# A change to a kernel

A Trainium2 kernel in raw Bass. Each change is traced through the code before it is run; then its result is given, and at the end why.

## The inputs

From the reference program:

~~~python
kernel_name = 'mk_cond_resid_d1_seqx_r4_f2d16c'
_drawn_inputs = setup_inputs
def setup_inputs(seed: int=0):
    np.random.seed(seed)
    _w = jnp.asarray
    def _rec_inputs():
        import jax
        import jax.numpy as jnp
        _rk = jax.random.key(seed)
        x = -0.000125 + 0.9999 * jax.random.normal(jax.random.fold_in(_rk, 1), (8, 512, 256), jnp.float32)
        _lenS = 512 - jax.random.randint(jax.random.fold_in(_rk, 7), (8,), 0, max(1, 512 // 4) + 1, jnp.int32)
        _lenS2 = 512 - jax.random.randint(jax.random.fold_in(_rk, 8), (8,), 0, max(1, 512 // 4) + 1, jnp.int32)
        cond_1024 = -0.00493535 + 1.00056 * jax.random.normal(jax.random.fold_in(_rk, 11), (8, 256), jnp.float32)
        return (x, cond_1024)
    x, cond_1024 = _rec_inputs()
    def _L0_cond_setup():
        import jax, jax.numpy as jnp
        import numpy as np
        INPUT_DIM = 256
        LATENT_DIM = 256
        key = jax.random.key(seed)
        ks = jax.random.split(key, 8)
        B, T = (64, 128)
        concat_dim = INPUT_DIM + LATENT_DIM
        s = lambda fan_in: 1.0 / np.sqrt(fan_in)
        return {'x': jax.random.normal(ks[0], (B, T, INPUT_DIM), dtype=jnp.float32), 'h0': jax.random.normal(ks[1], (B, LATENT_DIM), dtype=jnp.float32), 'w_W': jax.random.uniform(ks[2], (concat_dim, 2 * LATENT_DIM), jnp.float32, -s(concat_dim), s(concat_dim)), 'w_b': jax.random.uniform(ks[3], (2 * LATENT_DIM,), jnp.float32, -s(concat_dim), s(concat_dim)), 'wx_W': jax.random.uniform(ks[4], (INPUT_DIM, LATENT_DIM), jnp.float32, -s(INPUT_DIM), s(INPUT_DIM)), 'wx_b': jax.random.uniform(ks[5], (LATENT_DIM,), jnp.float32, -s(INPUT_DIM), s(INPUT_DIM)), 'wh_W': jax.random.uniform(ks[6], (LATENT_DIM, LATENT_DIM), jnp.float32, -s(LATENT_DIM), s(LATENT_DIM)), 'wh_b': jax.random.uniform(ks[7], (LATENT_DIM,), jnp.float32, -s(LATENT_DIM), s(LATENT_DIM))}
    _L0_cond_all = _L0_cond_setup()
    _L0_cond_in = {k: v for k, v in _L0_cond_all.items() if k in ('w_W', 'w_b', 'wx_W', 'wx_b', 'wh_W', 'wh_b')}
    del _L0_cond_all
    return {'x': x, 'cond_1024': cond_1024, 'L0_cond_w_W': _L0_cond_in['w_W'], 'L0_cond_w_b': _L0_cond_in['w_b'], 'L0_cond_wx_W': _L0_cond_in['wx_W'], 'L0_cond_wx_b': _L0_cond_in['wx_b'], 'L0_cond_wh_W': _L0_cond_in['wh_W'], 'L0_cond_wh_b': _L0_cond_in['wh_b']}
def setup_inputs(seed=0):
    import zlib
    import numpy as np
    out = dict(_drawn_inputs(seed))
    spreads = {}
    factors = {'L0_cond_w_b': 8.0, 'L0_cond_wh_b': 3.805}
    for name, (base, spread) in spreads.items():
        noise = np.random.default_rng([zlib.crc32(name.encode()), seed]).standard_normal(out[name].shape)
        drawn = base * np.exp(spread * noise) if base else spread * noise
        out[name] = jnp.asarray(drawn.astype(out[name].dtype))
    for name, factor in factors.items():
        out[name] = (out[name] * factor).astype(out[name].dtype)
    return out
~~~

## The kernel

This version passes the check below.

~~~python
import concourse.bass as bass
from concourse import mybir
from contextlib import ExitStack
def gated_recurrence(nc, x, h0, w_state, w_input, bias, out):
    fp32 = mybir.dt.float32
    bf16 = mybir.dt.bfloat16
    ALU = mybir.AluOpType
    ACT = mybir.ActivationFunctionType
    AX = mybir.AxisListType
    P = 128
    B = h0.shape[2]
    KC = h0.shape[1]
    G = KC * B
    T = x.shape[1] // G
    PARTS = 3
    GATES = w_state.shape[2] // (KC * P)
    R, Z, C = range(GATES)
    SLOTS = 4
    GROUP = 4
    BLOCK = 2 * GROUP
    NB = T // BLOCK
    HW = 3 * G + 4
    ctx = ExitStack()
    with ctx:
        def sb(name, shape, dt):
            return ctx.enter_context(nc.sbuf_tensor(name, shape, dt))
        def sem(name):
            return ctx.enter_context(nc.semaphore(name))
        X = sb("X", [P, NB + 1, BLOCK * G], fp32)
        xsplit = sb("xsplit", [P, 2, PARTS, GROUP * G], fp32)
        ws32 = sb("ws32", [P, KC, GATES * KC * P], fp32)
        wi32 = sb("wi32", [P, KC, GATES * KC * P], fp32)
        ws = sb("ws", [P, PARTS, KC, GATES * KC * P], bf16)
        wi = sb("wi", [P, PARTS, KC, GATES * KC * P], bf16)
        bias32 = sb("bias32", [P, (GATES + 1) * KC * P], fp32)
        bparts = sb("bparts", [P, PARTS, (GATES + 1) * KC * P], bf16)
        brows = sb("brows", [P, (GATES + 1) * KC * P], bf16)
        ones = sb("ones", [P, GROUP * B], bf16)
        hist = sb("hist", [P, 2, PARTS, HW], fp32)
        h0_sb = sb("h0_sb", [P, G], fp32)
        reset_row = sb("reset_row", [P, SLOTS * G], fp32)
        update_row = sb("update_row", [P, 3 * G], fp32)
        bank_r = [ctx.enter_context(nc.psum_tensor(f"bank_r{i}", [P, 512], fp32)) for i in range(2)]
        bank_z = [ctx.enter_context(nc.psum_tensor(f"bank_z{i}", [P, 512], fp32)) for i in range(2)]
        bank_c = [ctx.enter_context(nc.psum_tensor(f"bank_c{i}", [P, 512], fp32)) for i in range(2)]
        bank_m = ctx.enter_context(nc.psum_tensor("bank_m", [P, 512], fp32))
        bank_zs = ctx.enter_context(nc.psum_tensor("bank_zs", [P, 512], fp32))
        weights_in = [sem(f"weights_in{i}") for i in range(2)]
        small_in = sem("small_in")
        x_in = sem("x_in")
        bias_zeroed = sem("bias_zeroed")
        consts_ready = sem("consts_ready")
        split_act = sem("split_act")
        split_dve = sem("split_dve")
        weights_split = sem("weights_split")
        input_copied = sem("input_copied")
        input_mid = sem("input_mid")
        input_split = sem("input_split")
        state_ready = sem("state_ready")
        mid_ready = sem("mid_ready")
        low_ready = sem("low_ready")
        reset_summed = sem("reset_summed")
        hidden_summed = sem("hidden_summed")
        update_summed = sem("update_summed")
        reset_ready = sem("reset_ready")
        memory_ready = sem("memory_ready")
        update_reduced = sem("update_reduced")
        update_ready = sem("update_ready")
        candidate_ready = sem("candidate_ready")
        y_ready = sem("y_ready")
        y_out = sem("y_out")
        block = ctx.enter_context(nc.Block())
        def state(q, part=0):
            return hist[:, q, part, 2:2 + 3 * G:3]
        def upper(words):
            return words.bitcast(bf16)[:, 1::2]
        def state_upper(q, part):
            return hist[:, q, part, :].bitcast(bf16)[:, 5:5 + 6 * G:6]
        @block.sync
        def _(sp):
            sp.dma_start(ws32[:, :, :], w_state).then_inc(weights_in[0], 16)
            sp.dma_start(wi32[:, :, :], w_input).then_inc(weights_in[1], 16)
            for n in range(2):
                sp.dma_start(X[:, n * NB // 2:(n + 1) * NB // 2, :],
                             x[:, n * T * G // 2:(n + 1) * T * G // 2].rearrange("p (n c) -> p n c", c=BLOCK * G)
                             ).then_inc(x_in, 16)
            with sp.Fori(0, NB) as n:
                sp.wait_ge(y_ready, n * BLOCK + BLOCK)
                sp.dma_start(out[:, bass.ds(n * (BLOCK * G), BLOCK * G)],
                             X[:, bass.ds(n, 1), :].rearrange("p a c -> p (a c)")).then_inc(y_out, 16)
            sp.wait_ge(y_out, 16 * NB)
        @block.gpsimd
        def _(pool):
            nc.gpsimd.memset(bias32[:, :], 0.0).then_inc(bias_zeroed, 1)
            nc.gpsimd.memset(brows[:, :], 0.0).then_inc(consts_ready, 1)
            nc.gpsimd.memset(ones[:, :], 1.0).then_inc(consts_ready, 1)
            nc.gpsimd.memset(reset_row[:, :], 1.0).then_inc(bias_zeroed, 1)
            nc.gpsimd.memset(update_row[:, :], 0.0).then_inc(bias_zeroed, 1)
            pool.wait_ge(bias_zeroed, 3)
            nc.gpsimd.memset(reset_row[:, 0::SLOTS], 0.0).then_inc(consts_ready, 1)
            nc.gpsimd.memset(update_row[:, 1::3], -1.0).then_inc(consts_ready, 1)
            nc.gpsimd.memset(X[:, NB, :], 0.0).then_inc(consts_ready, 1)
        CONSTS = 5
        @block.scalar
        def _(act):
            act.dma_start(h0_sb[:, :], h0.rearrange("p k b -> p (k b)")).then_inc(small_in, 16)
            act.wait_ge(bias_zeroed, 1)
            for i in range(PARTS):
                act.dma_start(bias32[32 * i:32 * i + 1, :], bias).then_inc(small_in, 16)
            def first_part(parts, words, done):
                nc.scalar.activation(parts, words, ACT.Copy).then_inc(split_act, 1)
            act.wait_ge(small_in, 16 * (1 + PARTS))
            first_part(bparts[:, 0, :], bias32[:, :], 1)
            act.wait_ge(weights_in[0], 16)
            first_part(ws[:, 0], ws32[:, :, :], 2)
            act.wait_ge(weights_in[1], 16)
            first_part(wi[:, 0], wi32[:, :, :], 3)
            for i, (parts, words) in enumerate([(bparts[:, 1, :], bias32[:, :]), (ws[:, 1], ws32[:, :, :]),
                                                (wi[:, 1], wi32[:, :, :])]):
                act.wait_ge(split_dve, i + 1)
                nc.scalar.activation(parts, words, ACT.Copy).then_inc(split_act, 1)
            act.wait_ge(x_in, 32)
            for g in range(2):
                nc.scalar.activation(xsplit[:, g, 0, :], X[:, 0, g * GROUP * G:(g + 1) * GROUP * G],
                                     ACT.Copy).then_inc(input_copied, 1)
            act.wait_ge(consts_ready, CONSTS)
            with act.Fori(0, NB) as n:
                for s in range(BLOCK):
                    q, par = s % 2, s // GROUP
                    g = s // GROUP
                    if s % GROUP == 1:
                        nc.scalar.activation(
                            xsplit[:, g, 0, :],
                            X[:, bass.ds(n + 1, 1), g * GROUP * G:(g + 1) * GROUP * G].rearrange("p a c -> p (a c)"),
                            ACT.Copy).then_inc(input_copied, 1)
                    act.wait_ge(reset_summed, n * BLOCK + (s + 1))
                    nc.scalar.activation(reset_row[:, SLOTS - 1::SLOTS],
                                         bank_r[par][:, (s % GROUP) * G:(s % GROUP + 1) * G],
                                         ACT.Sigmoid).then_inc(reset_ready, 1)
                    act.wait_ge(memory_ready, n * BLOCK + (s + 1))
                    nc.scalar.activation(
                        hist[:, q, 0, 1:1 + 3 * G].rearrange("p (g k) -> p g k", k=3)[:, :, 0::2],
                        bank_m[:, SLOTS - 1:SLOTS * G:SLOTS].unsqueeze(2).to_broadcast([P, G, 2]),
                        ACT.Tanh).then_inc(candidate_ready, 1)
                    act.wait_ge(update_reduced, n * BLOCK + (s + 1))
                    nc.scalar.activation(update_row[:, 2::3], bank_zs[:, 0:G], ACT.Sigmoid).then_inc(update_ready, 1)
        @block.vector
        def _(dve):
            both = [(bparts[:, 0, :], bparts[:, 1, :], bparts[:, 2, :], bias32[:, :]),
                    (ws[:, 0], ws[:, 1], ws[:, 2], ws32[:, :, :]),
                    (wi[:, 0], wi[:, 1], wi[:, 2], wi32[:, :, :])]
            for i, (hi, mid, lo, words) in enumerate(both):
                dve.wait_ge(split_act, i + 1)
                nc.vector.tensor_tensor(words, words, hi, ALU.subtract).then_inc(split_dve, 1)
            for i, (hi, mid, lo, words) in enumerate(both):
                dve.wait_ge(split_act, len(both) + i + 1)
                nc.vector.tensor_tensor(lo, words, mid, ALU.subtract).then_inc(split_dve, 1)
            dve.wait_ge(split_dve, 2 * len(both))
            dve.wait_ge(consts_ready, CONSTS)
            for i in range(PARTS):
                nc.vector.tensor_copy(brows[32 * i:32 * i + 1, :], bparts[32 * i:32 * i + 1, i, :]
                                      ).then_inc(weights_split, 1)
            for g in range(2):
                dve.wait_ge(input_copied, g + 1)
                nc.vector.tensor_tensor(xsplit[:, g, 1, :], xsplit[:, g, 0, :], upper(xsplit[:, g, 0, :]),
                                        ALU.subtract).then_inc(input_mid, 1)
                dve.wait_ge(input_mid, g + 1)
                nc.vector.tensor_tensor(xsplit[:, g, 2, :], xsplit[:, g, 1, :], upper(xsplit[:, g, 1, :]),
                                        ALU.subtract).then_inc(input_split, 1)
            dve.wait_ge(small_in, 16 * (1 + PARTS))
            nc.vector.tensor_copy(state(0), h0_sb[:, :]).then_inc(state_ready, 1)
            dve.wait_ge(state_ready, 1)
            nc.vector.tensor_tensor(state(0, 1), state(0), state_upper(0, 0), ALU.subtract).then_inc(mid_ready, 1)
            dve.wait_ge(mid_ready, 1)
            nc.vector.tensor_tensor(state(0, 2), state(0, 1), state_upper(0, 1), ALU.subtract).then_inc(low_ready, 1)
            with dve.Fori(0, NB) as n:
                for s in range(BLOCK):
                    q, par, new = s % 2, s // GROUP, 1 - s % 2
                    g = s // GROUP
                    dve.wait_ge(hidden_summed, n * BLOCK + (s + 1))
                    dve.wait_ge(reset_ready, n * BLOCK + (s + 1))
                    cols = (s % GROUP) * G * SLOTS
                    nc.vector.tensor_tensor_scan(bank_m[:, 0:SLOTS * G], reset_row[:, :],
                                                 bank_c[par][:, cols:cols + SLOTS * G], 0.0,
                                                 ALU.mult, ALU.add).then_inc(memory_ready, 1)
                    dve.wait_ge(update_summed, n * BLOCK + (s + 1))
                    cols = (s % GROUP) * G * PARTS
                    nc.vector.tensor_reduce(
                        bank_zs[:, 0:G],
                        bank_z[par][:, cols:cols + PARTS * G].rearrange("p (k c) -> p c k", k=PARTS),
                        AX.X, ALU.add).then_inc(update_reduced, 1)
                    dve.wait_ge(candidate_ready, n * BLOCK + (s + 1))
                    dve.wait_ge(update_ready, n * BLOCK + (s + 1))
                    nc.vector.tensor_tensor_scan(hist[:, new, 0, 0:3 * G], update_row[:, :],
                                                 hist[:, q, 0, 1:1 + 3 * G], 0.0,
                                                 ALU.mult, ALU.add).then_inc(state_ready, 1)
                    dve.wait_ge(state_ready, n * BLOCK + (s + 2))
                    nc.vector.tensor_tensor(state(new, 1), state(new), state_upper(new, 0),
                                            ALU.subtract).then_inc(mid_ready, 1)
                    dve.wait_ge(mid_ready, n * BLOCK + (s + 2))
                    nc.vector.tensor_tensor(state(new, 2), state(new, 1), state_upper(new, 1),
                                            ALU.subtract).then_inc(low_ready, 1)
                    y = X[:, bass.ds(n, 1), s * G:(s + 1) * G].rearrange("p a c -> p (a c)")
                    nc.vector.tensor_tensor(y, y, state(new), ALU.add).then_inc(y_ready, 1)
                    if s % GROUP == 1:
                        dve.wait_ge(input_copied, n * 2 + (g + 3))
                        nc.vector.tensor_tensor(xsplit[:, g, 1, :], xsplit[:, g, 0, :], upper(xsplit[:, g, 0, :]),
                                                ALU.subtract).then_inc(input_mid, 1)
                    if s % GROUP == 2:
                        dve.wait_ge(input_mid, n * 2 + (g + 3))
                        nc.vector.tensor_tensor(xsplit[:, g, 2, :], xsplit[:, g, 1, :], upper(xsplit[:, g, 1, :]),
                                                ALU.subtract).then_inc(input_split, 1)
        @block.tensor
        def _(pe):
            def weights(w, part, kc, gate, o):
                c = (gate * KC + o) * P
                return w[:, part, kc, c:c + P]
            def state_part(q, part, kc):
                return hist[:, q, part, :].bitcast(bf16)[:, 5 + 6 * B * kc:5 + 6 * B * kc + 6 * B:6]
            def state_parts(q, kc):
                return hist[:, q, :, :].bitcast(bf16)[:, :, 5 + 6 * B * kc:5 + 6 * B * kc + 6 * B:6]
            def input_part(g, part, kc):
                return xsplit[:, g, part, :].rearrange("p (t k b) -> p t k b", k=KC, b=B)[:, :, kc, :].bitcast(bf16)[:, :, 1::2]
            def in_group(gate, par, o, slot=0):
                if gate == R:
                    return bank_r[par][:, 0:GROUP * G].rearrange("p (t o b) -> p t o b", o=KC, b=B)[:, :, o, :]
                if gate == Z:
                    v = bank_z[par][:, 0:GROUP * PARTS * G].rearrange("p (t k o b) -> p t k o b", k=PARTS, o=KC, b=B)
                    return v[:, :, 0, o, :]
                v = bank_c[par][:, 0:GROUP * SLOTS * G].rearrange("p (t o b k) -> p t o b k", o=KC, b=B, k=SLOTS)
                return v[:, :, o, :, slot]
            PAIRS = [(2, 0), (1, 1), (0, 2), (1, 0), (0, 1), (0, 0)]
            def input_products(g, par):
                for gate, row, slot in ((R, 0, 0), (Z, 1, 0), (C, 2, 0), (C, 3, SLOTS - 1)):
                    for o in range(KC):
                        yield (in_group(gate, par, o, slot), brows[:, (row * KC + o) * P:(row * KC + o + 1) * P],
                               ones[:, :], o == 0 and slot == 0)
                for gate in (R, Z, C):
                    for o in range(KC):
                        for kc in range(KC):
                            for i, j in PAIRS:
                                yield (in_group(gate, par, o, SLOTS - 1), weights(wi, i, kc, gate, o),
                                       input_part(g, j, kc), False)
            def issue(product):
                to, stationary, moving, first = product
                nc.tensor.matmul(to, stationary, moving, start=first, stop=True, skip_group_check=True)
            pe.wait_ge(weights_split, PARTS)
            pe.wait_ge(input_split, 1)
            for product in input_products(0, 0):
                issue(product)
            with pe.Fori(0, NB) as n:
                for s in range(BLOCK):
                    q, par, s4 = s % 2, s // GROUP, s % GROUP
                    if s4 == 0:
                        ahead = list(input_products(1 - par, 1 - par))
                        each = len(ahead) // GROUP
                    def reset_sums(i, j):
                        for o in range(KC):
                            for kc in range(KC):
                                c = s4 * G + o * B
                                last = nc.tensor.matmul(bank_r[par][:, c:c + B], weights(ws, i, kc, R, o),
                                                        state_part(q, j, kc), start=False, stop=True,
                                                        skip_group_check=True)
                        return last
                    pe.wait_ge(state_ready, n * BLOCK + (s + 1))
                    for i in (2, 1, 0):
                        reset_sums(i, 0)
                    pe.wait_ge(mid_ready, n * BLOCK + (s + 1))
                    for i in (1, 0):
                        reset_sums(i, 1)
                    pe.wait_ge(low_ready, n * BLOCK + (s + 1))
                    reset_sums(0, 2).then_inc(reset_summed, 1)
                    hidden = bank_c[par][:, s4 * SLOTS * G:(s4 + 1) * SLOTS * G].rearrange(
                        "p (o b k) -> p o k b", o=KC, k=SLOTS)
                    for o in range(KC):
                        for kc in range(KC):
                            for i in (2, 1, 0):
                                last = nc.tensor.matmul(hidden[:, o, 0:PARTS, :], weights(ws, i, kc, C, o),
                                                        state_parts(q, kc), start=False, stop=True,
                                                        skip_group_check=True)
                    last.then_inc(hidden_summed, 1)
                    update = bank_z[par][:, s4 * PARTS * G:(s4 + 1) * PARTS * G].rearrange(
                        "p (k o b) -> p o k b", o=KC, k=PARTS)
                    for o in range(KC):
                        for kc in range(KC):
                            for i in (2, 1, 0):
                                last = nc.tensor.matmul(update[:, o, :, :], weights(ws, i, kc, Z, o),
                                                        state_parts(q, kc), start=False, stop=True,
                                                        skip_group_check=True)
                    last.then_inc(update_summed, 1)
                    if s4 == 0:
                        pe.wait_ge(input_split, n * 2 + (par + 2))
                    for product in ahead[s4 * each:(s4 + 1) * each]:
                        issue(product)
def kernel(x, cond_1024, L0_cond_w_W, L0_cond_w_b, L0_cond_wx_W, L0_cond_wx_b, L0_cond_wh_W, L0_cond_wh_b):
    import numpy as np
    import concourse.bacc as bacc
    from concourse.bass_utils import run_bass_kernel_spmd
    x, h0 = np.asarray(x), np.asarray(cond_1024)
    w_W, w_b = np.asarray(L0_cond_w_W), np.asarray(L0_cond_w_b)
    wx_W, wx_b = np.asarray(L0_cond_wx_W), np.asarray(L0_cond_wx_b)
    wh_W, wh_b = np.asarray(L0_cond_wh_W), np.asarray(L0_cond_wh_b)
    B, T, D = x.shape
    P = 128
    KC = D // P
    def rows(w):
        return np.ascontiguousarray(w.reshape(KC, P, -1).transpose(1, 0, 2))
    arrays = {
        "x": np.ascontiguousarray(x.reshape(B, T, KC, P).transpose(3, 1, 2, 0).reshape(P, T * KC * B)),
        "h0": np.ascontiguousarray(h0.reshape(B, KC, P).transpose(2, 1, 0)),
        "w_state": rows(np.concatenate([w_W[D:], wh_W], axis=1)),
        "w_input": rows(np.concatenate([w_W[:D], wx_W], axis=1)),
        "bias": np.ascontiguousarray(np.concatenate([w_b, wh_b, wx_b])[None, :]),
    }
    nc = bacc.Bacc("TRN2", target_bir_lowering=False, num_devices=1)
    args = [nc.dram_tensor(name, a.shape, mybir.dt.from_np(a.dtype), kind="ExternalInput").ap()
            for name, a in arrays.items()]
    out = nc.dram_tensor("y", arrays["x"].shape, mybir.dt.float32, kind="ExternalOutput").ap()
    gated_recurrence(nc, *args, out)
    r = run_bass_kernel_spmd(nc, [arrays], core_ids=[0])
    y = r.results[0]["y"]
    return np.ascontiguousarray(y.reshape(P, T, KC, B).transpose(3, 1, 2, 0).reshape(B, T, D))
~~~

## The check

Each version is built for the chip and then run in the instruction-level simulator with its race detector on. The run must end, and the outputs must be finite and agree with the reference within bounds. A version can fail by a data race, a semaphore race, a deadlock, NaN or inf, wrong values, a read of memory that it has not written, or a refusal by the build. The simulator fills memory that was never written with NaN and refuses most reads of bytes that still belong to an earlier tile. The race detector takes semaphore waits and drains, with what follows from them, as order. Queue order serves between TensorE's matmuls and transposes, except in the row-tile case below; on another engine it does not order a compute instruction's write after an earlier compute instruction's read, whatever the distance. It also counts as data races, when nothing orders them, two engines on one PSUM bank and 32-partition quadrant, reads included; two matmuls from different row tiles of one tiling mode into one bank and quadrant; and two Pool instructions in which different Q7 cores both read or both write the same 16 partitions, the cores being counted from each operand's start partition. A wait on an engine's compute instruction covers its earlier compute instructions. Most reads of SBUF or PSUM bytes last written under another tensor's name are refused, padding included.

## Change 1, to the kernel above

~~~diff
--- before.py
+++ after.py
@@ -15,7 +15,6 @@
     PARTS = 3
     GATES = w_state.shape[2] // (KC * P)
     R, Z, C = range(GATES)
-    SLOTS = 4
     GROUP = 4
     BLOCK = 2 * GROUP
     NB = T // BLOCK
@@ -38,17 +37,22 @@
         ones = sb("ones", [P, GROUP * B], bf16)
         hist = sb("hist", [P, 2, PARTS, HW], fp32)
         h0_sb = sb("h0_sb", [P, G], fp32)
-        reset_row = sb("reset_row", [P, SLOTS * G], fp32)
+        reset_row = sb("reset_row", [P, 2 * G], fp32)
+        memory_row = sb("memory_row", [P, 2, GROUP, 2 * G], fp32)
+        warm = sb("warm", [P, 1], fp32)
         update_row = sb("update_row", [P, 3 * G], fp32)
         bank_r = [ctx.enter_context(nc.psum_tensor(f"bank_r{i}", [P, 512], fp32)) for i in range(2)]
         bank_z = [ctx.enter_context(nc.psum_tensor(f"bank_z{i}", [P, 512], fp32)) for i in range(2)]
         bank_c = [ctx.enter_context(nc.psum_tensor(f"bank_c{i}", [P, 512], fp32)) for i in range(2)]
-        bank_m = ctx.enter_context(nc.psum_tensor("bank_m", [P, 512], fp32))
+        bank_rm = ctx.enter_context(nc.psum_tensor("bank_rm", [P, 512], fp32))
+        reset_sum, memory = bank_rm[:, 0:G], bank_rm[:, 2 * G:4 * G]
         bank_zs = ctx.enter_context(nc.psum_tensor("bank_zs", [P, 512], fp32))
+        update_sum = bank_zs[:, 0:G]
         weights_in = [sem(f"weights_in{i}") for i in range(2)]
         small_in = sem("small_in")
         x_in = sem("x_in")
         bias_zeroed = sem("bias_zeroed")
+        warm_zeroed = sem("warm_zeroed")
         consts_ready = sem("consts_ready")
         split_act = sem("split_act")
         split_dve = sem("split_dve")
@@ -56,6 +60,8 @@
         input_copied = sem("input_copied")
         input_mid = sem("input_mid")
         input_split = sem("input_split")
+        candidate_bank_filled = sem("candidate_bank_filled")
+        candidate_input_ready = sem("candidate_input_ready")
         state_ready = sem("state_ready")
         mid_ready = sem("mid_ready")
         low_ready = sem("low_ready")
@@ -63,6 +69,8 @@
         hidden_summed = sem("hidden_summed")
         update_summed = sem("update_summed")
         reset_ready = sem("reset_ready")
+        reset_reduced = sem("reset_reduced")
+        hidden_reduced = sem("hidden_reduced")
         memory_ready = sem("memory_ready")
         update_reduced = sem("update_reduced")
         update_ready = sem("update_ready")
@@ -74,6 +82,10 @@
             return hist[:, q, part, 2:2 + 3 * G:3]
         def upper(words):
             return words.bitcast(bf16)[:, 1::2]
+        def part_sums(bank, s4):
+            return bank[:, s4 * PARTS * G:(s4 + 1) * PARTS * G].rearrange("p (k c) -> p k c", k=PARTS)
+        def candidate_input(par):
+            return bank_c[par][:, GROUP * PARTS * G:GROUP * (PARTS + 1) * G]
         def state_upper(q, part):
             return hist[:, q, part, :].bitcast(bf16)[:, 5:5 + 6 * G:6]
         @block.sync
@@ -91,19 +103,21 @@
             sp.wait_ge(y_out, 16 * NB)
         @block.gpsimd
         def _(pool):
+            nc.gpsimd.memset(warm[:, :], 0.0).then_inc(warm_zeroed, 1)
             nc.gpsimd.memset(bias32[:, :], 0.0).then_inc(bias_zeroed, 1)
             nc.gpsimd.memset(brows[:, :], 0.0).then_inc(consts_ready, 1)
             nc.gpsimd.memset(ones[:, :], 1.0).then_inc(consts_ready, 1)
-            nc.gpsimd.memset(reset_row[:, :], 1.0).then_inc(bias_zeroed, 1)
+            nc.gpsimd.memset(reset_row[:, :], 0.0).then_inc(consts_ready, 1)
             nc.gpsimd.memset(update_row[:, :], 0.0).then_inc(bias_zeroed, 1)
-            pool.wait_ge(bias_zeroed, 3)
-            nc.gpsimd.memset(reset_row[:, 0::SLOTS], 0.0).then_inc(consts_ready, 1)
+            pool.wait_ge(bias_zeroed, 2)
             nc.gpsimd.memset(update_row[:, 1::3], -1.0).then_inc(consts_ready, 1)
             nc.gpsimd.memset(X[:, NB, :], 0.0).then_inc(consts_ready, 1)
         CONSTS = 5
         @block.scalar
         def _(act):
             act.dma_start(h0_sb[:, :], h0.rearrange("p k b -> p (k b)")).then_inc(small_in, 16)
+            act.wait_ge(warm_zeroed, 1)
+            nc.scalar.activation(warm[:, :], warm[:, :], ACT.Sigmoid)
             act.wait_ge(bias_zeroed, 1)
             for i in range(PARTS):
                 act.dma_start(bias32[32 * i:32 * i + 1, :], bias).then_inc(small_in, 16)
@@ -124,26 +138,29 @@
                 nc.scalar.activation(xsplit[:, g, 0, :], X[:, 0, g * GROUP * G:(g + 1) * GROUP * G],
                                      ACT.Copy).then_inc(input_copied, 1)
             act.wait_ge(consts_ready, CONSTS)
+            act.wait_ge(candidate_bank_filled, 1)
+            nc.scalar.activation(memory_row[:, 0, :, 1::2], candidate_input(0), ACT.Copy
+                                 ).then_inc(candidate_input_ready, 1)
             with act.Fori(0, NB) as n:
                 for s in range(BLOCK):
-                    q, par = s % 2, s // GROUP
-                    g = s // GROUP
-                    if s % GROUP == 1:
+                    q, par, s4 = s % 2, s // GROUP, s % GROUP
+                    if s4 == 1:
                         nc.scalar.activation(
-                            xsplit[:, g, 0, :],
-                            X[:, bass.ds(n + 1, 1), g * GROUP * G:(g + 1) * GROUP * G].rearrange("p a c -> p (a c)"),
+                            xsplit[:, par, 0, :],
+                            X[:, bass.ds(n + 1, 1), par * GROUP * G:(par + 1) * GROUP * G].rearrange("p a c -> p (a c)"),
                             ACT.Copy).then_inc(input_copied, 1)
-                    act.wait_ge(reset_summed, n * BLOCK + (s + 1))
-                    nc.scalar.activation(reset_row[:, SLOTS - 1::SLOTS],
-                                         bank_r[par][:, (s % GROUP) * G:(s % GROUP + 1) * G],
-                                         ACT.Sigmoid).then_inc(reset_ready, 1)
+                    if s4 == 3:
+                        nc.scalar.activation(memory_row[:, 1 - par, :, 1::2], candidate_input(1 - par), ACT.Copy
+                                             ).then_inc(candidate_input_ready, 1)
+                    act.wait_ge(reset_reduced, n * BLOCK + (s + 1))
+                    nc.scalar.activation(reset_row[:, 1::2], reset_sum, ACT.Sigmoid).then_inc(reset_ready, 1)
+                    act.wait_ge(update_reduced, n * BLOCK + (s + 1))
+                    nc.scalar.activation(update_row[:, 2::3], update_sum, ACT.Sigmoid).then_inc(update_ready, 1)
                     act.wait_ge(memory_ready, n * BLOCK + (s + 1))
                     nc.scalar.activation(
                         hist[:, q, 0, 1:1 + 3 * G].rearrange("p (g k) -> p g k", k=3)[:, :, 0::2],
-                        bank_m[:, SLOTS - 1:SLOTS * G:SLOTS].unsqueeze(2).to_broadcast([P, G, 2]),
+                        memory[:, 1::2].unsqueeze(2).to_broadcast([P, G, 2]),
                         ACT.Tanh).then_inc(candidate_ready, 1)
-                    act.wait_ge(update_reduced, n * BLOCK + (s + 1))
-                    nc.scalar.activation(update_row[:, 2::3], bank_zs[:, 0:G], ACT.Sigmoid).then_inc(update_ready, 1)
         @block.vector
         def _(dve):
             both = [(bparts[:, 0, :], bparts[:, 1, :], bparts[:, 2, :], bias32[:, :]),
@@ -175,22 +192,25 @@
             nc.vector.tensor_tensor(state(0, 2), state(0, 1), state_upper(0, 1), ALU.subtract).then_inc(low_ready, 1)
             with dve.Fori(0, NB) as n:
                 for s in range(BLOCK):
-                    q, par, new = s % 2, s // GROUP, 1 - s % 2
-                    g = s // GROUP
+                    q, par, s4, new = s % 2, s // GROUP, s % GROUP, 1 - s % 2
+                    dve.wait_ge(reset_summed, n * BLOCK + (s + 1))
+                    nc.vector.tensor_reduce(reset_sum, part_sums(bank_r[par], s4).rearrange("p k c -> p c k"),
+                                            AX.X, ALU.add).then_inc(reset_reduced, 1)
                     dve.wait_ge(hidden_summed, n * BLOCK + (s + 1))
+                    nc.vector.tensor_reduce(memory_row[:, par, s4, 0::2],
+                                            part_sums(bank_c[par], s4).rearrange("p k c -> p c k"),
+                                            AX.X, ALU.add).then_inc(hidden_reduced, 1)
+                    dve.wait_ge(update_summed, n * BLOCK + (s + 1))
+                    nc.vector.tensor_reduce(update_sum, part_sums(bank_z[par], s4).rearrange("p k c -> p c k"),
+                                            AX.X, ALU.add).then_inc(update_reduced, 1)
+                    if s4 == 0:
+                        dve.wait_ge(candidate_input_ready, n * 2 + (par + 1))
+                    dve.wait_ge(hidden_reduced, n * BLOCK + (s + 1))
                     dve.wait_ge(reset_ready, n * BLOCK + (s + 1))
-                    cols = (s % GROUP) * G * SLOTS
-                    nc.vector.tensor_tensor_scan(bank_m[:, 0:SLOTS * G], reset_row[:, :],
-                                                 bank_c[par][:, cols:cols + SLOTS * G], 0.0,
+                    nc.vector.tensor_tensor_scan(memory, reset_row[:, :], memory_row[:, par, s4, :], 0.0,
                                                  ALU.mult, ALU.add).then_inc(memory_ready, 1)
-                    dve.wait_ge(update_summed, n * BLOCK + (s + 1))
-                    cols = (s % GROUP) * G * PARTS
-                    nc.vector.tensor_reduce(
-                        bank_zs[:, 0:G],
-                        bank_z[par][:, cols:cols + PARTS * G].rearrange("p (k c) -> p c k", k=PARTS),
-                        AX.X, ALU.add).then_inc(update_reduced, 1)
+                    dve.wait_ge(update_ready, n * BLOCK + (s + 1))
                     dve.wait_ge(candidate_ready, n * BLOCK + (s + 1))
-                    dve.wait_ge(update_ready, n * BLOCK + (s + 1))
                     nc.vector.tensor_tensor_scan(hist[:, new, 0, 0:3 * G], update_row[:, :],
                                                  hist[:, q, 0, 1:1 + 3 * G], 0.0,
                                                  ALU.mult, ALU.add).then_inc(state_ready, 1)
@@ -202,92 +222,80 @@
                                             ALU.subtract).then_inc(low_ready, 1)
                     y = X[:, bass.ds(n, 1), s * G:(s + 1) * G].rearrange("p a c -> p (a c)")
                     nc.vector.tensor_tensor(y, y, state(new), ALU.add).then_inc(y_ready, 1)
-                    if s % GROUP == 1:
-                        dve.wait_ge(input_copied, n * 2 + (g + 3))
-                        nc.vector.tensor_tensor(xsplit[:, g, 1, :], xsplit[:, g, 0, :], upper(xsplit[:, g, 0, :]),
-                                                ALU.subtract).then_inc(input_mid, 1)
-                    if s % GROUP == 2:
-                        dve.wait_ge(input_mid, n * 2 + (g + 3))
-                        nc.vector.tensor_tensor(xsplit[:, g, 2, :], xsplit[:, g, 1, :], upper(xsplit[:, g, 1, :]),
-                                                ALU.subtract).then_inc(input_split, 1)
+                    if s4 == 1:
+                        dve.wait_ge(input_copied, n * 2 + (par + 3))
+                        nc.vector.tensor_tensor(xsplit[:, par, 1, :], xsplit[:, par, 0, :],
+                                                upper(xsplit[:, par, 0, :]), ALU.subtract).then_inc(input_mid, 1)
+                    if s4 == 2:
+                        dve.wait_ge(input_mid, n * 2 + (par + 3))
+                        nc.vector.tensor_tensor(xsplit[:, par, 2, :], xsplit[:, par, 1, :],
+                                                upper(xsplit[:, par, 1, :]), ALU.subtract).then_inc(input_split, 1)
         @block.tensor
         def _(pe):
             def weights(w, part, kc, gate, o):
                 c = (gate * KC + o) * P
                 return w[:, part, kc, c:c + P]
-            def state_part(q, part, kc):
-                return hist[:, q, part, :].bitcast(bf16)[:, 5 + 6 * B * kc:5 + 6 * B * kc + 6 * B:6]
-            def state_parts(q, kc):
-                return hist[:, q, :, :].bitcast(bf16)[:, :, 5 + 6 * B * kc:5 + 6 * B * kc + 6 * B:6]
+            def state_parts(q, n, kc):
+                return hist[:, q, 0:n, :].bitcast(bf16)[:, :, 5 + 6 * B * kc:5 + 6 * B * (kc + 1):6]
             def input_part(g, part, kc):
                 return xsplit[:, g, part, :].rearrange("p (t k b) -> p t k b", k=KC, b=B)[:, :, kc, :].bitcast(bf16)[:, :, 1::2]
-            def in_group(gate, par, o, slot=0):
-                if gate == R:
-                    return bank_r[par][:, 0:GROUP * G].rearrange("p (t o b) -> p t o b", o=KC, b=B)[:, :, o, :]
-                if gate == Z:
-                    v = bank_z[par][:, 0:GROUP * PARTS * G].rearrange("p (t k o b) -> p t k o b", k=PARTS, o=KC, b=B)
-                    return v[:, :, 0, o, :]
-                v = bank_c[par][:, 0:GROUP * SLOTS * G].rearrange("p (t o b k) -> p t o b k", o=KC, b=B, k=SLOTS)
-                return v[:, :, o, :, slot]
+            def step_sums(bank, s4, n, o):
+                return part_sums(bank, s4)[:, 0:n, o * B:(o + 1) * B]
+            def group_sums(bank, o):
+                return bank[:, 0:GROUP * PARTS * G].rearrange("p (t k c) -> p t k c", k=PARTS, c=G)[:, :, 0, o * B:(o + 1) * B]
+            def group_candidates(par, o):
+                return candidate_input(par).rearrange("p (t c) -> p t c", c=G)[:, :, o * B:(o + 1) * B]
             PAIRS = [(2, 0), (1, 1), (0, 2), (1, 0), (0, 1), (0, 0)]
             def input_products(g, par):
-                for gate, row, slot in ((R, 0, 0), (Z, 1, 0), (C, 2, 0), (C, 3, SLOTS - 1)):
+                HIDDEN, CANDIDATE = 2, 3
+                for to, bias_of, gate in ((lambda o: group_sums(bank_c[par], o), HIDDEN, None),
+                                          (lambda o: group_candidates(par, o), CANDIDATE, C),
+                                          (lambda o: group_sums(bank_r[par], o), R, R),
+                                          (lambda o: group_sums(bank_z[par], o), Z, Z)):
                     for o in range(KC):
-                        yield (in_group(gate, par, o, slot), brows[:, (row * KC + o) * P:(row * KC + o + 1) * P],
-                               ones[:, :], o == 0 and slot == 0)
-                for gate in (R, Z, C):
+                        c = (bias_of * KC + o) * P
+                        yield to(o), brows[:, c:c + P], ones[:, :], o == 0 and bias_of != CANDIDATE
+                    if gate is None:
+                        continue
                     for o in range(KC):
                         for kc in range(KC):
                             for i, j in PAIRS:
-                                yield (in_group(gate, par, o, SLOTS - 1), weights(wi, i, kc, gate, o),
-                                       input_part(g, j, kc), False)
+                                yield to(o), weights(wi, i, kc, gate, o), input_part(g, j, kc), False
             def issue(product):
                 to, stationary, moving, first = product
-                nc.tensor.matmul(to, stationary, moving, start=first, stop=True, skip_group_check=True)
+                return nc.tensor.matmul(to, stationary, moving, start=first, stop=True, skip_group_check=True)
             pe.wait_ge(weights_split, PARTS)
             pe.wait_ge(input_split, 1)
             for product in input_products(0, 0):
-                issue(product)
+                last = issue(product)
+            last.then_inc(candidate_bank_filled, 1)
             with pe.Fori(0, NB) as n:
                 for s in range(BLOCK):
                     q, par, s4 = s % 2, s // GROUP, s % GROUP
                     if s4 == 0:
                         ahead = list(input_products(1 - par, 1 - par))
                         each = len(ahead) // GROUP
-                    def reset_sums(i, j):
+                    def state_products(bank, gate, i, n):
                         for o in range(KC):
                             for kc in range(KC):
-                                c = s4 * G + o * B
-                                last = nc.tensor.matmul(bank_r[par][:, c:c + B], weights(ws, i, kc, R, o),
-                                                        state_part(q, j, kc), start=False, stop=True,
+                                last = nc.tensor.matmul(step_sums(bank, s4, n, o), weights(ws, i, kc, gate, o),
+                                                        state_parts(q, n, kc), start=False, stop=True,
                                                         skip_group_check=True)
                         return last
+                    if s4 == 0:
+                        pe.wait_ge(candidate_input_ready, n * 2 + (par + 1))
                     pe.wait_ge(state_ready, n * BLOCK + (s + 1))
-                    for i in (2, 1, 0):
-                        reset_sums(i, 0)
+                    state_products(bank_r[par], R, 2, 1)
+                    state_products(bank_c[par], C, 2, 1)
+                    state_products(bank_z[par], Z, 2, 1)
                     pe.wait_ge(mid_ready, n * BLOCK + (s + 1))
-                    for i in (1, 0):
-                        reset_sums(i, 1)
+                    state_products(bank_r[par], R, 1, 2)
                     pe.wait_ge(low_ready, n * BLOCK + (s + 1))
-                    reset_sums(0, 2).then_inc(reset_summed, 1)
-                    hidden = bank_c[par][:, s4 * SLOTS * G:(s4 + 1) * SLOTS * G].rearrange(
-                        "p (o b k) -> p o k b", o=KC, k=SLOTS)
-                    for o in range(KC):
-                        for kc in range(KC):
-                            for i in (2, 1, 0):
-                                last = nc.tensor.matmul(hidden[:, o, 0:PARTS, :], weights(ws, i, kc, C, o),
-                                                        state_parts(q, kc), start=False, stop=True,
-                                                        skip_group_check=True)
-                    last.then_inc(hidden_summed, 1)
-                    update = bank_z[par][:, s4 * PARTS * G:(s4 + 1) * PARTS * G].rearrange(
-                        "p (k o b) -> p o k b", o=KC, k=PARTS)
-                    for o in range(KC):
-                        for kc in range(KC):
-                            for i in (2, 1, 0):
-                                last = nc.tensor.matmul(update[:, o, :, :], weights(ws, i, kc, Z, o),
-                                                        state_parts(q, kc), start=False, stop=True,
-                                                        skip_group_check=True)
-                    last.then_inc(update_summed, 1)
+                    state_products(bank_r[par], R, 0, 3).then_inc(reset_summed, 1)
+                    state_products(bank_c[par], C, 1, 3)
+                    state_products(bank_c[par], C, 0, 3).then_inc(hidden_summed, 1)
+                    state_products(bank_z[par], Z, 1, 3)
+                    state_products(bank_z[par], Z, 0, 3).then_inc(update_summed, 1)
                     if s4 == 0:
                         pe.wait_ge(input_split, n * 2 + (par + 2))
                     for product in ahead[s4 * each:(s4 + 1) * each]:
~~~

### Trace

1. The diff, hunk by hunk.
   - `SLOTS` goes. `reset_row` becomes [P, 32]. `memory_row` [P, 2, 4, 32] and `warm` [P, 1] are new.
   - `bank_m` becomes `bank_rm`, with `reset_sum` at columns 0:16 and `memory` at 32:64. `update_sum` names `bank_zs[:, 0:16]`.
   - New semaphores: `warm_zeroed`, `candidate_bank_filled`, `candidate_input_ready`, `reset_reduced`, `hidden_reduced`.
   - Pool memsets are rearranged, and its wait becomes `bias_zeroed` 2.
   - ACT: a warming Sigmoid, a copy of candidate inputs before the loop and at `s4 == 3`, and update before Tanh.
   - DVE: three reduces, then a scan over 32 columns.
   - PE: `bank_r` and `bank_c` take a part layout, products are issued in a new order, and there is a new wait at `s4 == 0`.

2. Sizes: B=8, KC=2, G=16, T=512, NB=64. `bank_r` and `bank_z` use 4·3·16 = 192 columns, and `bank_c` uses 192+64 = 256 of 512. PSUM tensors number 2+2+2+1+1 = 8, one bank each. SBUF growth is about 1 KiB per partition.

3. Do the Pool counts fit? `bias_zeroed` gets 1 from `bias32` and 1 from `update_row`, so `wait_ge(bias_zeroed, 2)` needs both. `consts_ready` is raised by brows, ones, reset_row, the -1.0 memset and X row NB: 5, equal to `CONSTS`. ACT's `bias_zeroed` 1 is met by `bias32`, the first increment issued on Pool. The second memset cannot precede it on any one core, and all eight must signal each instruction. `warm` is zeroed, then read after `warm_zeroed` 1, and nobody else touches it.

4. Written bits. `o == 0 and bias_of != CANDIDATE` gives start to the first HIDDEN product of `bank_c`, and to the first product of each of `bank_r` and `bank_z`. The Trainium skill's PSUM page says such a matmul clears the bits of the whole 2 KiB bank over the quadrants written. Does a start erase candidate sums? HIDDEN comes before CANDIDATE, and nothing later in that group starts `bank_c`, so no. Candidate columns 192:256 then overwrite first and accumulate afterwards.

5. Are all three parts written before a reduce? `group_sums` fills k=0. For R, `(2,1)` adds to k=0, `(1,2)` adds to k=0 and overwrites k=1, and `(0,3)` adds to k=0,1 and overwrites k=2. C and Z run (2,1), (1,3), (0,3), which fills k=0..2 too. R keeps its previous six products. C and Z lose (2,1), (2,2) and (1,2) partly: only i=2 with parts 1 and 2 are dropped, terms far below fp32 interest.

6. Part readiness: n=1 reads `hist[:, q, 0:1]` after `state_ready`, n=2 after `mid_ready`, n=3 after `low_ready`. The slice 5:53:6 (kc=0) and 53:101:6 (kc=1) each give 8 elements within 104. The parameter `n` shadows the loop register only inside the helper, where no semaphore value is built.

7. Arithmetic of the short scan. `reset_row` is [0, r, 0, r, ...] and `memory_row` is [h, cin, ...]. Slot 0 gives h; slot 1 gives r·h + cin. Tanh takes `memory[:, 1::2]`, the right 16. The hidden bias (row 2) enters k=0 of `bank_c` and so is multiplied by r; wx_b (row 3) enters the candidate columns. Both match the old code's slots.

8. `ahead` holds 2 + 26 + 26 + 26 = 80 products, `each` = 20. At s4=0 go 0..19, at s4=1 20..39, then 40..59 and 60..79. `bank_c` takes 0..27, so it is finished during s4=1; `bank_r` takes 28..53, `bank_z` 54..79.

9. Does ACT's copy at `s4 == 3` collide with PE on `bank_c[1 - par]`? Before it, ACT passed `update_reduced` of s4=2, which follows `update_summed` of s4=2, raised by a matmul behind products 20..39. Matmuls complete in program order, so 0..27 have landed. Products 40..79 use other banks. PE's next writes to that bank are in the following group, behind `candidate_input_ready`.

10. Values of that semaphore: 1 before the loop, n*2+2 at s=3, n*2+3 at s=7. PE and DVE wait n*2+1 at s=0 and n*2+2 at s=4. For n=0: 1, 2. For n=31: 63, 64. For n=63: 127, 128; the last copy makes 129 and reads a bank filled from the zero X row. No wait is unreachable. DVE's read of the bank comes after `hidden_summed`, so after PE's wait, and is ordered behind ACT's read.

11. `bank_rm`: DVE writes `reset_sum`, ACT reads it after `reset_reduced`, DVE writes `memory` after `reset_ready`, ACT reads it after `memory_ready`, and the next `reset_sum` write comes after `candidate_ready`. Strictly alternating. `bank_zs`: write, `update_reduced`, read, `update_ready`, next write. Also closed.

12. PE against DVE on the sums: DVE reduces `bank_r[par]` while PE writes `bank_c[par]`, `bank_z[par]`, then banks of `1 - par`. PE's next write to any par bank waits for the next `state_ready`, raised behind all three reduces. The first `ahead` writes after a group change also stand behind that wait.

13. `memory_row` bytes: even columns by DVE, waited by `hidden_reduced`; odd by ACT, waited at s4=0. ACT overwrites the other half's odd columns long after `memory_ready` of their last scan. DVE's rewrite of an even slot comes eight steps after its scan read, with `candidate_ready` replies between; that orders write after read.

14. Is there a cycle in the reordered waits? ACT needs `reset_reduced`, `update_reduced`, `memory_ready`. DVE issues both reduces before waiting `reset_ready`, and waits `update_ready` after the memory scan. No cycle. Before the loop, ACT waits `candidate_bank_filled`; PE needs only `weights_split` and `input_split` 1, both from work ACT has already fed.

15. WAR on rows and hist: ACT's writes to `reset_row` and `update_row` at step s follow DVE increments of step s, behind the scans of s-1. ACT's Tanh writes `hist[q]` after `memory_ready` of s, behind the scan of s-1. DVE's scan into `hist[new]` follows `update_summed`, behind PE's reads of s-1. `xsplit[par]` is rewritten at s4=1 after `update_reduced` of s4=0, behind PE's reads in the previous group.

16. Operands: the candidate copy has output [P, 4, 16] and input [P, 64], both 64 elements in the same t, c order. Each side is a legal fp32 pattern, PSUM to SBUF on ACT. The Trainium skill does not say that the dimension lists must match. The scan has two SBUF inputs, both starting at partition 0.

17. Weighing: no fault was found. The riskiest access is ACT's copy from `bank_c[1 - par]`, closed by `act.wait_ge(update_reduced, ...)` of s4=2 before it and `pe.wait_ge(candidate_input_ready, ...)` after it. A small doubt stays on the unequal dimension lists. The forecast is a pass.

Verdict before the run: it passes the check (chance of passing: 88 in 100).

### Result

The version passed the check.

## Why change 1 passed

A near version failed with a data race:

~~~text
PsumBankConflict: PSUM bank conflict (core 0): Activation READ(bank_c0) and the earlier PE WRITE(bank_c0) both use PSUM bank 4, partitions 0-31, and nothing orders them: the earlier instruction is PE instruction #106 and engine Activation is only synchronized with PE instructions through #80.
Prior Instruction I-590 :  PE Matmult out=[dt.float32@bank_c0_set:[[512, 128], [16, 3], [1, 8]]] in=[dt.bfloat16@hist_set+53:[[624, 128], [104, 3], [6, 8]], dt.bfloat16@ws_set+1280:[[4608, 128], [1, 128]]] start_tensor_calc=False stop_tensor_calc=True tile_size=(128, 128) tile_position=(0, 0) 
[cut]
~~~

From that version to this one:

~~~diff
--- before.py
+++ after.py
@@ -283,4 +283,6 @@
                                                         skip_group_check=True)
                         return last
+                    if s4 == 0:
+                        pe.wait_ge(candidate_input_ready, n * 2 + (par + 1))
                     pe.wait_ge(state_ready, n * BLOCK + (s + 1))
                     state_products(bank_r[par], R, 2, 1)
~~~

The weak place is ACT's copy of `candidate_input(...)` out of `bank_c`, because PE adds each step's hidden sums into the same bank. The columns are disjoint, but the Trainium skill's PSUM page puts the collision at bank and 32-partition quadrant, and the check applies the same rule.

The near version lacks only `pe.wait_ge(candidate_input_ready, n * 2 + (par + 1))`. Its message fits the first trip. The prologue issues 80 products, and `candidate_bank_filled` synchronizes ACT through #80. Six groups of four matmuls follow. PE #106 is then the second matmul of `state_products(bank_c[par], C, 0, 3)`, which matches `bank_c0_set`, the `[16, 3]` output and `hist_set+53`. Likely the ACT read is the copy before the loop, since of PE's signals only `candidate_bank_filled` stands before it. DVE's wait on the same semaphore protects `memory_row`; it reaches PE only through the next `state_ready`, so it does not hold PE's products of step 0.

In the passing version PE needs value 1 before its first state product, and the copy raises that value when it completes. The copies at `s4 == 3` raise n*2+2 and n*2+3, and PE waits for these at the next `s4 == 0`. The fill side is ordered too: products 0..27 land by `s4 == 1`, and ACT has passed `update_reduced` of `s4 == 2` before it copies.

On a chip. No chip run of this version is shown, and a pass in the simulator leaves that open.

The trace in hindsight. The forecast was right. Steps 9 and 10 decided it: the fill is complete before the copy, and PE's wait at `s4 == 0` follows the copy, including value 1 on the first trip.

Step 3 calls `bias32` "the first increment issued on Pool". The first is the `warm` memset on `warm_zeroed`; `bias32` is first on `bias_zeroed` only.

Step 5 says C and Z "lose (2,1), (2,2) and (1,2) partly". The call `state_products(bank_c[par], C, 1, 3)` keeps weight part 1 with state part 2, and Z does the same; only the two products of weight part 2 with state parts 1 and 2 go.

The pass settles, for build and simulator, step 16's doubt about unequal dimension lists.

To carry over. When a change makes one engine read part of a PSUM bank in which another engine accumulates other columns, check for a wait on both sides of the read, the pre-loop read and first trip included. A consumer's wait on a third engine holds back the writer only from the point where the writer waits in turn, directly or through other engines, for something that the consumer does after that wait.
